# A change to a kernel

A Trainium2 kernel in raw Bass for eight cores. Each change is traced through the code before it is run; then its result is given, and at the end why.

## The inputs

The reference program's inputs, by name, type and shape, before any split over the cores:

~~~text
x: float32 [8, 1024, 128]
adj: int32 [1024, 1024]
L0_gnn_Wq: float32 [128, 128]
L0_gnn_bq: float32 [128]
L0_gnn_Wk: float32 [128, 128]
L0_gnn_bk: float32 [128]
L0_gnn_Wv: float32 [128, 128]
L0_gnn_bv: float32 [128]
L0_gnn_Wo: float32 [128, 128]
L0_gnn_bo: float32 [128]
L0_gnn_gamma: float32 [128]
L0_gnn_beta: float32 [128]
L1_gnn_W: float32 [128, 128]
L1_gnn_a: float32 [256, 1]
L2_gnn_wq: float32 [128, 128]
L2_gnn_bq: float32 [128]
L2_gnn_wk: float32 [128, 128]
L2_gnn_bk: float32 [128]
L2_gnn_wv: float32 [128, 128]
L2_gnn_bv: float32 [128]
L2_gnn_wo: float32 [128, 128]
L2_gnn_bo: float32 [128]
L3_gnn_W: float32 [8, 128, 16]
L3_gnn_a_src: float32 [8, 16]
L3_gnn_a_dst: float32 [8, 16]
L3_gnn_beta_tilde: float32 []
L3_gnn_W_out: float32 [128, 128]
~~~

## The kernel

This version passes the check below. Parts that the changes do not touch are left out, as marked.

~~~python
from contextlib import ExitStack
import numpy as np
import concourse.bass as bass
from concourse import mybir
F32 = mybir.dt.float32
F32R = mybir.dt.float32r
BF16 = mybir.dt.bfloat16
I32 = mybir.dt.int32
ACT = mybir.ActivationFunctionType
ALU = mybir.AluOpType
AX = mybir.AxisListType
P = 128
B, N, D = 8, 1024, 128
T = N // P
HALF = 512
NH = N // HALF
H0, DH0 = 4, 32
H3, DH3 = 8, 16
SLOT3 = 32
SCALE = 1.0 / float(np.sqrt(DH0))
E_HI, E_LO = float(np.exp(10.0)), float(np.exp(-10.0))
BIG = 1e38
FLOOR = -1e30
ALPHA = 0.2
PRIOR_EPS = 1e-6
LN_EPS = 1e-5
EXP_AND_LN = 6
RING = 6
UNITS0 = 2 * NH * T
CHUNKS0 = NH * T
CAPPED = range(7, 28, 4)
O0_AT = 24
PREPARE_AT = 3
MASK_AHEAD = 3
EDGES_AT = 4
EDGES_EARLY = 3
UNITS2 = T * H0
EARLY_HEADS = 1
WARM = 4
COPY_LAG, T_LAG, VALUES_LAG = 2, 1, 1
PT_RING = 8
CHUNKS3 = H3 * T // 4
REFILL = 3
SHARED = (3, 5, 9, 12)
G0_DONE = 13
FACTORS_SPREAD = (2, 3, 0, 1, 7, 4, 5, 6)
ROW_TILE = 32
FACTORS_KEPT = (3, 7, 2, 6)
def by_gpsimd(n):
    return (2, 3) if n in SHARED else (3,)
POOL_ORDER = [(n, k) for n in range(CHUNKS3) for k in by_gpsimd(n)]
VECTOR_ORDER = [(0, 2), (1, 2), (0, 0), (0, 1), (1, 0), (1, 1)]
# ... lines 53 to 57 left out
def tiles_until(order, n):
    return 1 + max(at for at, (m, _) in enumerate(order) if m <= n)
WQ, WK, WV, WO = 0, 1, 2, 3
WOUT3 = 8
MATRICES = ["L0_gnn_Wq", "L0_gnn_Wk", "L0_gnn_Wv", "L0_gnn_Wo", "L2_gnn_wq", "L2_gnn_wk", "L2_gnn_wv",
            "L2_gnn_wo", "L3_gnn_W_out"]
COLS = ["L0_gnn_bq", "L0_gnn_bk", "L2_gnn_bq", "L2_gnn_bk"]
ROWS = ["L0_gnn_bv", "L0_gnn_bo", "L0_gnn_gamma", "L0_gnn_beta", "L2_gnn_bv", "L2_gnn_bo",
        "L1_gnn_a", "L3_gnn_a_src", "L3_gnn_a_dst"]
SQUARE = len(MATRICES)
BV0, BO0, GAMMA, BETA, BV2, BO2, A1, _, A3_SRC, A3_DST = range(10)
SIGNALS = (
# ... lines 70 to 86 left out
    def __init__(self, eng, sem):
        self.eng, self.sem, self.n = eng, sem, 0
    def __call__(self, ins):
        self.n += 1
        ins.then_inc(self.sem, 1)
        self.eng.wait_ge(self.sem, self.n)
def blocks(ap):
    return ap.rearrange("p (t d) -> p t d", d=P)
def spread(ap, n):
    return ap.unsqueeze(2).broadcast_to((ap.shape[0], ap.shape[1], n))
def repeat(ap, n):
    return ap.unsqueeze(1).broadcast_to((ap.shape[0], n, ap.shape[1]))
def build(nc, a, out):
    with ExitStack() as ctx:
        def sb(name, shape, dt=F32):
            return ctx.enter_context(nc.sbuf_tensor(name, shape, dt))
        def sem(name):
            return ctx.enter_context(nc.semaphore(name))
# ... lines 105 to 115 left out
        ident = sb("ident", [P, P])
# ... lines 117 to 122 left out
        pick_q = sb("pick_q", [P, H0, 6, DH0], F32R)
        amax = sb("amax", [P, 8])
        xin = sb("xin", [P, N])
        xs = sb("xs", [P, N])
        hn = sb("hn", [P, N])
# ... lines 128 to 135 left out
        empty_row = mask_free[0:1, N:2 * N]
        scratch = pair[:, 1, :]
        cn3 = hn[:]
        v3 = sb("v3", [P, T, H3, SLOT3])
        bnst = sb("bnst", [P, T, 6])
        mv = sb("mv", [P, T, 2])
        veps, lnv, isd, nwt, rstd = (sb(n, [P, T]) for n in ("veps", "lnv", "isd", "nwt", "rstd"))
        dmax1 = sb("dmax1", [P, 2])
        small1 = sb("small1", [P, 4, T])
        small2 = sb("small2", [P, 3, UNITS2])
        dm1, c1, d1, rz1 = (small1[:, i, :] for i in range(4))
        v1 = pair[:].rearrange("p a (t c) -> p (a t) c", c=256)
        tiles1 = [ring[:, i, :] for i in range(RING)] + [xin[:], vn[:]]
# ... lines 149 to 158 left out
        with nc.sbuf_tensor("kq0", [P, 2, N], F32) as kq0:
            k0T, q0T = kq0[:, 0, :], kq0[:, 1, :]
        with (nc.sbuf_tensor("parts", [P, 4, N], F32R) as parts,
              nc.sbuf_tensor("stacks", [P, 2 * H0, N], F32R) as stacks):
# ... lines 163 to 167 left out
        psum = ctx.enter_context(nc.psum_tensor("psum", [P, 3, N], F32))
        acc = ctx.enter_context(nc.psum_tensor("acc", [P, NH, HALF], F32))
        def slot0(u):
            return (u if u < O0_AT else u + 1) % 3
        slot = [psum[:, i, :] for i in range(3)]
        def cap(u):
            return pair[:, 0, CAPPED.index(u) % 2 * HALF:(CAPPED.index(u) % 2 + 1) * HALF]
        def stack_at(i, h, of_q):
            return slot[(2 + 2 * h + of_q) % 3][:, i * HALF:(i + 1) * HALF]
        def stacked(i, h):
            return i * H0 + h + 1
        def tile3(n, k):
            if k in by_gpsimd(n):
                return pool_ring3[POOL_ORDER.index((n, k)) % len(pool_ring3)]
            return ring3[VECTOR_ORDER.index((n, k)) % len(ring3)]
# ... lines 183 to 189 left out
        S = {name: sem(name) for name in SIGNALS.split()}
# ... lines 191 to 194 left out
        def _(sp):
            for i in range(NH):
                cs = slice(i * HALF, (i + 1) * HALF)
                sp.dma_start(xin[:, cs], a["x"][:, cs]).then_inc(S[f"x_in{i}"], 16)
            sp.wait_ge(S["x_in1"], 16)
            for c in range(T):
                sp.dma_start(edge[:, c, :].bitcast(I32), a["adjT"][c * P:(c + 1) * P, :]).then_inc(adjT_in[c], 16)
            sp.dma_start(wT[:, 4:SQUARE, :], a["matrices"][:, 4:SQUARE, :]).then_inc(S["weights_in"], 16)
            sp.dma_start(w1[:, 0:P], a["L1_gnn_W"]).then_inc(S["weights_in"], 16)
            sp.dma_start(w3[:, 0:P], a["L3_gnn_W"]).then_inc(S["weights_in"], 16)
            sp.dma_start(beta3[:, 0:1], a["L3_gnn_beta_tilde"].broadcast_to((P, 1))).then_inc(S["weights_in"], 16)
            for c in range(T):
                if c >= 2:
                    sp.wait_ge(S["maskN_ready"], c - 1)
                sp.dma_start(adj_stage[:, c % 2, :].bitcast(I32),
                             a["adj"][c * P:(c + 1) * P, :]).then_inc(adj_in[c % 2], 16)
            for i in range(NH):
                cs = slice(i * HALF, (i + 1) * HALF)
                sp.wait_ge(S["x_done"], i + 1)
                sp.dma_start(out[:, cs], xs[:, cs]).then_inc(S["x_stored"], 16)
            sp.wait_ge(S["x_stored"], NH * 16)
        n_weights = 16 * 4
        @block.gpsimd
        def _(pool):
            pool.memset(ident[:], 0.0).then_inc(S["pool_link"], 1)
            pool.wait_ge(S["pool_link"], 1)
            pool.affine_select(out=ident[:], in_=ident[:], compare_op=ALU.not_equal, fill=1.0, base=0,
                               pattern=[[-1, P]], channel_multiplier=1).then_inc(S["pool_link"], 1)
            pool.memset(ones[:], 1.0)
            pool.memset(onesB[:], 1.0)
            pool.memset(pick_k[:].bitcast(F32), 0.0)
            pool.memset(pick_q[:].bitcast(F32), 0.0).then_inc(S["pool_link"], 1)
            pool.wait_ge(S["pool_link"], 3)
            pool.tensor_copy(identB[:], ident[:])
            for picked, at in ((pick_k, 1), (pick_k, 3), (pick_q, 2), (pick_q, 3)):
                last = pool.tensor_copy(picked[:, :, at, :], ident[:].rearrange("p (h f) -> p h f", h=H0))
            last.then_inc(S["consts"], 1)
            pool.wait_ge(S["hT_psum"], 2)
            pool.tensor_scalar(hn[:], hn[:], 0.0, None, ALU.max).then_inc(S["pool_link"], 1)
            pool.wait_ge(S["pool_link"], 4)
            pool.wait_ge(S["rows_in"], 16)
            pool.tensor_tensor(blocks(hn[:]), blocks(hn[:]), repeat(rows[:, BO0, :], T), ALU.add)
            pool.tensor_tensor(blocks(xin[:]), blocks(xin[:]), repeat(rows[:, BETA, :], T),
                               ALU.add).then_inc(S["biased"], 1)
            def upper_bound(u):
                half, c = u // 2 // T, u // 2 % T
                if half == 0:
                    pool.wait_ge(S["mask0_ready"], c + 1)
                if CAPPED.index(u) >= 2:
                    pool.wait_ge(S["p0_ready"], CAPPED[CAPPED.index(u) - 2] + 1)
                pool.tensor_scalar(cap(u), maskB[:, c, half * HALF:(half + 1) * HALF], E_HI, E_LO, ALU.add,
                                   ALU.max).then_inc(S["cap_ready"], 1)
            for m in range(CHUNKS0):
                for u in (2 * m + 4, 2 * m + 5):
                    if u in CAPPED:
                        upper_bound(u)
                if m % T and m < CHUNKS0 - 1:
                    half = slice(m // T * HALF, (m // T + 1) * HALF)
                    pool.wait_ge(S["ctx0_read"], m + 1)
                    if m % T > 1:
                        pool.wait_ge(S["ctx0_added"], m - m // T - 1)
                    pool.tensor_tensor(ctx0[:, half], ctx0[:, half], part0[:, m % 2, :],
                                       ALU.add).then_inc(S["ctx0_added"], 1)
            pool.wait_ge(S["s0_ready"], UNITS0)
            for c in range(T):
                if c == 1:
                    pool.wait_ge(S["h_ready"], 6)
                pool.wait_ge(adj_in[c % 2], 16 * (c // 2 + 1))
                pool.tensor_scalar(maskB[:, c, :], adj_stage[:, c % 2, :].bitcast(I32), 0.0, -BIG, ALU.is_equal,
                                   ALU.mult).then_inc(S["maskN_ready"], 1)
            pool.wait_ge(S["maskN_ready"], T)
            pool.memset(v3[:], 0.0).then_inc(S["v3_zero"], 1)
            pool.wait_ge(S["h_ready"], 6)
            pool.tensor_tensor(blocks(xs[:]), blocks(xs[:]), repeat(rows[:, BO2, :], T),
                               ALU.add).then_inc(S["biased"], 1)
            for c in range(T):
                pool.wait_ge(S["g_ready"], c + 1)
                pool.tensor_tensor(edge[:, c, :], edge[:, c, :], mask1[:, c, :], ALU.mult).then_inc(S["edge_ready"], 1)
            pool.wait_ge(S["edge_ready"], T)
            for n in range(CHUNKS3):
                for k in by_gpsimd(n):
                    tile = tile3(n, k)
                    pool.wait_ge(S["t3_ready"], POOL_ORDER.index((n, k)) + 1)
                    pool.tensor_tensor(tile, tile, edge[:, n % T, :], ALU.mult).then_inc(S["p3_pool"], 1)
        @block.tensor
        def _(pe):
            mm = nc.tensor.matmul
            def transpose_blocks(dst, src):
                for t in range(T):
                    last = nc.tensor.transpose(dst[:, t * P:(t + 1) * P], src[:, t * P:(t + 1) * P], ident[:])
                return last
            def transpose_half(dst, src, i):
                for t in range(i * T // 2, (i + 1) * T // 2):
                    last = nc.tensor.transpose(dst[:, t * P:(t + 1) * P], src[:, t * P:(t + 1) * P], ident[:])
                return last
            def keep_clock(dst, products):
                for _ in range(products):
                    mm(dst, ident[:], ident[:], start=True, stop=True)
            def h_transposed(layer, i, dst):
                pe.wait_ge(S["h_ready"], 2 * layer + i + 1)
                transpose_half(dst, hx, i).then_inc(S["hT_psum"], 1)
            def project_T(layer, dst, w, i):
                pe.wait_ge(S["hT_ready"], 2 * layer + i + 1)
                return mm(dst[:, i * HALF:(i + 1) * HALF], w, hT[:, i * HALF:(i + 1) * HALF],
                          start=True, stop=True)
            def project_rows(dst, lhs, w, i):
                for t in range(i * T // 2, (i + 1) * T // 2):
                    last = mm(dst[:, t * P:(t + 1) * P], lhs[:, t * P:(t + 1) * P], w, start=True, stop=True)
                return last
            def project_values(k):
                for i in range(2):
                    last = project_rows(acc[:].rearrange("p i c -> p (i c)"), hT, wT[:, 4 * k + WV, :], i)
                last.then_inc(S["v_psum"], 1)
# ... lines 308 to 321 left out
            def first_projections():
                values = acc[:].rearrange("p i c -> p (i c)")
                h_transposed(0, 0, slot[2])
                pe.wait_ge(S["weights0_in"], 2 * 16)
                for i in range(NH):
                    project_T(0, slot[0], wT[:, WK, :], i).then_inc(S["k_psum"], 1)
                    project_T(0, slot[1], wT[:, WQ, :], i).then_inc(S["q_psum"], 1)
                    if i == 0:
                        h_transposed(0, 1, slot[2])
                    last = project_rows(values, hT, wT[:, WV, :], i)
                last.then_inc(S["v_psum"], 1)
            def queries_keys():
                for i in range(NH):
                    h_transposed(2, i, slot[2])
                    if i == 1:
                        stack_heads(0, range(EARLY_HEADS, H0))
                    project_T(2, slot[0], wT[:, 4 + WK, :], i).then_inc(S["k_psum"], 1)
                    project_T(2, slot[1], wT[:, 4 + WQ, :], i).then_inc(S["q_psum"], 1)
                    if i == 0:
                        keep_clock(slot[2][:, HALF:HALF + P], WARM)
                        stack_heads(0, range(EARLY_HEADS))
                project_values(1)
                stack_heads(1)
            def layer0():
                def scores(n):
                    half, c = n // T, n % T
                    cols_q = slice(half * HALF, (half + 1) * HALF)
                    if 2 * n == O0_AT + 2:
                        pe.wait_ge(S["o0_read"], 1)
                    if n >= 1:
                        pe.wait_ge(S["e0_done"], 2 * n if 2 * n == O0_AT else 2 * n - 1)
                    dst = [slot[slot0(2 * n + h // 2)][:, h % 2 * HALF:(h % 2 + 1) * HALF] for h in range(H0)]
                    for h in range(H0):
                        hs = slice(h * DH0, (h + 1) * DH0)
                        last = mm(dst[h], k0T[hs, c * P:(c + 1) * P], q0T[hs, cols_q],
                                  start=True, stop=2 * n + h // 2 in CAPPED)
                    if half == 0:
                        pe.wait_ge(S["mask0_ready"], c + 1)
                    for u in (2 * n, 2 * n + 1):
                        if u in CAPPED:
                            continue
                        for i in range(2):
                            last = mm(dst[u % 2 * 2 + i], identB[:], maskB[:, c, cols_q], start=False, stop=True)
                        last.then_inc(S["s0_ready"], 2 if u + 1 in CAPPED else 1)
                def values(m):
                    c = m % T
                    pe.wait_ge(S["p0_ready"], 2 * m + 2)
                    if m == 0:
                        pe.wait_ge(S["v_ready"], 1)
                    for k, read, done in ((1, "z0_read", "z0_done"), (0, "ctx0_read", "pv0_done")):
                        if m >= 1:
                            pe.wait_ge(S[read], m)
                        for h in range(H0):
                            lhs = vn[:, c * P + h * DH0:c * P + (h + 1) * DH0] if k == 0 else ones[:, 0:DH0]
                            last = mm(acc[h * DH0:(h + 1) * DH0, k, :], lhs,
                                      ring[:, (2 * m + h // 2) % RING, (h % 2) * HALF:(h % 2 + 1) * HALF],
                                      start=True, stop=True)
                        last.then_inc(S[done], 1)
                pe.wait_ge(S["k0_ready"], NH)
                pe.wait_ge(S["q0_ready"], NH)
                for n in range(CHUNKS0):
                    scores(n)
                    if 2 * n + 2 == O0_AT:
                        pe.wait_ge(S["ctx0_added"], T - 1)
                        pe.wait_ge(S["ctx0_read"], T)
                        pe.wait_ge(S["e0_done"], O0_AT - 2)
                        project_rows(slot[O0_AT % 3], ctx0, wT[:, WO, :], 0).then_inc(S["o0_psum"], 1)
                    if n:
                        values(n - 1)
                values(CHUNKS0 - 1)
                pe.wait_ge(S["ctx0_read"], CHUNKS0)
                pe.wait_ge(S["ctx0_added"], CHUNKS0 - NH - 1)
                for t in range(T // 2, T):
                    bs, of_half = slice(t * P, (t + 1) * P), slice(t * P - HALF, (t + 1) * P - HALF)
                    mm(slot[0][:, bs], ctx0[:, bs], wT[:, WO, :], start=True, stop=False)
                    last = mm(slot[0][:, bs], part0[:, (CHUNKS0 - 1) % 2, of_half], wT[:, WO, :],
                              start=False, stop=True)
                last.then_inc(S["o0_psum"], 1)
# ... lines 400 to 430 left out
                def scores(w):
                    blk, h = w // H0, w % H0
                    if w >= 2:
                        pe.wait_ge(S["nm2_ready"], w - 1)
                    for i in range(NH):
                        cs = slice(i * HALF, (i + 1) * HALF)
                        last = mm(slot[1 - w % 2][:, cs], qs[:, h, blk * P:(blk + 1) * P], ks[:, h, cs],
                                  start=True, stop=True)
                    last.then_inc(S["s2_ready"], 1)
                def transposed(w):
                    pe.wait_ge(S["p2_ready"], w + 1)
                    for i, copied in enumerate(("t2_even", "t2_odd")):
                        if w:
                            pe.wait_ge(S[copied], w)
                        transpose_half(slot[2], ring[:, w % RING, :], i).then_inc(S["t2_psum"], 1)
# ... lines 446 to 471 left out
                def degrees(i):
                    for c in range(T):
                        last = mm(slot[2][0:1, i * HALF:(i + 1) * HALF], onesB[:],
                                  mask1[:, c, i * HALF:(i + 1) * HALF], start=(c == 0), stop=(c == T - 1))
                    last.then_inc(S["degree_psum"], 1)
# ... lines 477 to 507 left out
                def row_factor(h, dst, i, group):
                    rs, cs = slice(group * ROW_TILE, (group + 1) * ROW_TILE), slice(i * HALF, (i + 1) * HALF)
                    at = group * ROW_TILE + h
                    return mm(dst[i], ident[rs, at:at + 1].broadcast_to((ROW_TILE, P)), tB[rs, cs],
                              start=True, stop=True)
                def row_factors(heads, dsts):
                    for at, (h, dst) in enumerate(zip(heads, dsts)):
                        for i in range(NH):
                            last = row_factor(h, dst, i, (2 * at + i) % 4)
                        last.then_inc(S["r3_psum"], 1)
# ... lines 518 to 574 left out
        def _(act):
            link = Links(act, S["act_link"])
            go = nc.scalar.activation
            act.dma_start(wT[:, 0:4, :], a["matrices"][:, 0:4, :]).then_inc(S["weights0_in"], 16)
            with nc.allow_non_contiguous_dma("a few columns, once"):
                act.dma_start(cols[:], a["columns"]).then_inc(S["weights0_in"], 16)
            act.add_instruction(mybir.InstLoadActFuncSet(act_func_set_id=EXP_AND_LN,
                                                         name=nc.get_next_instruction_name(),
                                                         engine=mybir.EngineType.Activation))
            isds = [0]
            def inverse_deviation(i):
                ts = slice(i * T // 2, (i + 1) * T // 2)
                isds[0] += 1
                act.wait_ge(S["var_ready"], isds[0])
                link(go(lnv[:, ts], veps[:, ts], ACT.Ln))
                go(isd[:, ts], lnv[:, ts], ACT.Exp, scale=-0.5).then_inc(S["isd_ready"], 1)
            def h_transposed(layer, halves=range(2), at=0):
                for i in halves:
                    act.wait_ge(S["hT_psum"], 2 * layer + i + 1)
                    cs = slice(i * HALF, (i + 1) * HALF)
                    src = acc[:, i, :] if layer == 1 else slot[at][:, cs]
                    go(hT[:, cs], src, ACT.Relu, accum_out=hsum[:, i:i + 1]).then_inc(S["hT_ready"], 1)
            def keys0(i):
                cs = slice(i * HALF, (i + 1) * HALF)
                act.wait_ge(S["k_psum"], i + 1)
                go(k0T[:, cs], slot[0][:, cs], ACT.Identity, bias=cols[:, 1:2]).then_inc(S["k0_ready"], 1)
            def upper_parts(i):
                cs = slice(i * HALF, (i + 1) * HALF)
                act.wait_ge(S["k_psum"], NH + i + 1)
                go(k_parts[:, 0, cs], slot[0][:, cs], ACT.Identity, bias=cols[:, 3:4]).then_inc(S["k_hi"], 1)
                act.wait_ge(S["q_psum"], NH + i + 1)
                go(q_parts[:, 0, cs], slot[1][:, cs], ACT.Identity, bias=cols[:, 2:3]).then_inc(S["q_hi"], 1)
            def stacked_keys(i, heads=range(H0)):
                cs = slice(i * HALF, (i + 1) * HALF)
                for h in heads:
                    act.wait_ge(S["stack_psum"], 2 * stacked(i, h) - 1)
                    go(ks[:, h, cs], stack_at(i, h, 0), ACT.Copy).then_inc(S["k_stacked"], 1)
            def softplus():
                act.wait_ge(S["beta_e"], 1)
                link(go(beta3[:, 1:2], beta3[:, 1:2], ACT.Exp, scale=-1.0))
                go(beta3[:, 1:2], beta3[:, 1:2], ACT.Ln, bias=1.0).then_inc(S["beta_ready"], 1)
            def layer0():
                def weights(u):
                    act.wait_ge(S["s0_ready"], u + 1)
                    if u >= RING:
                        act.wait_ge(S["pv0_done"], (u - RING) // 2 + 1)
                    go(ring[:, u % RING, :], slot[slot0(u)], ACT.Exp, scale=SCALE).then_inc(S["e0_done"], 1)
                def inverse_sums(m):
                    act.wait_ge(S["z0_done"], m + 1)
                    if m >= 2:
                        act.wait_ge(S["ctx0_read"], m - 1)
                    go(rzs[:, m % 2, :], acc[:, 1, :], ACT.Ln).then_inc(S["z0_read"], 1)
                    act.wait_ge(S["z0_read"], m + 1)
                    go(rzs[:, m % 2, :], rzs[:, m % 2, :], ACT.Exp, scale=-1.0).then_inc(S["rz0_ready"], 1)
                def edge_mask(c):
                    act.wait_ge(S["edge_relu"], c + 1)
                    go(mask1[:, c, :], edge[:, c, :], ACT.Sign).then_inc(S["mask1_ready"], 1)
                for n in range(CHUNKS0):
                    if n >= 2:
                        inverse_sums(n - 2)
                    weights(2 * n)
                    if EDGES_AT < n <= EDGES_AT + T:
                        edge_mask(n - EDGES_AT - 1)
                    if n == PREPARE_AT + 1:
                        softplus()
                    if n == O0_AT // 2 + 2:
                        inverse_deviation(0)
                    weights(2 * n + 1)
                inverse_sums(CHUNKS0 - 2)
                inverse_deviation(0)
                inverse_sums(CHUNKS0 - 1)
            def edge_powers(chunks):
                for c in chunks:
                    act.wait_ge(S["mask1_ready"], c + 1)
                    link(go(edge[:, c, :], edge[:, c, :], ACT.Ln, scale=amax[:, 3:4], bias=amax[:, 4:5]))
                    go(edge[:, c, :], edge[:, c, :], ACT.Exp, scale=beta3[:, 2:3]).then_inc(S["g_ready"], 1)
            def layer1():
                edge_powers(range(1, EDGES_EARLY))
                act.wait_ge(S["s1_shifted"], 1)
                go(tB[:, 0:HALF], tA[:, 0:HALF], ACT.Exp, scale=-(1 - ALPHA)).then_inc(S["r1_ready"], 1)
                act.wait_ge(S["dm1_ready"], 1)
                go(c1, dm1, ACT.Exp, scale=1 - ALPHA)
                go(d1, dm1, ACT.Exp, scale=ALPHA).then_inc(S["c1_ready"], 1)
                act.wait_ge(S["s1_shifted"], 2)
                go(tB[:, HALF:N], tA[:, HALF:N], ACT.Exp, scale=-(1 - ALPHA)).then_inc(S["r1_ready"], 1)
                edge_powers(range(EDGES_EARLY, T))
                def negative(i):
                    cs = slice(i * HALF, (i + 1) * HALF)
                    act.wait_ge(S["neg1_ready"], i + 1)
                    go(tC[:, cs], tC[:, cs], ACT.Exp).then_inc(S["e1_ready"], 1)
                negative(0)
                inverse_deviation(0)
                h_transposed(2, [0], at=2)
                negative(1)
                upper_parts(0)
                inverse_deviation(1)
                stacked_keys(0, range(EARLY_HEADS))
                h_transposed(2, [1], at=2)
                stacked_keys(0, range(EARLY_HEADS, H0))
                upper_parts(1)
            def layer2():
                def weights(w):
                    act.wait_ge(S["nm2_ready"], w + 1)
                    go(ring[:, w % RING, :], ring[:, w % RING, :], ACT.Exp, scale=-1.0,
                       bias=nm2[:, w:w + 1], accum_out=z2[:, w:w + 1]).then_inc(S["p2_ready"], 1)
                def copy_odd(w):
                    act.wait_ge(S["t2_psum"], 2 * w + 2)
                    if w >= PT_RING:
                        act.wait_ge(S["pv2_done"], (w - PT_RING) // H0 + 1)
                    go(pT[w % PT_RING][:, HALF:N], slot[2][:, HALF:N], ACT.Copy).then_inc(S["t2_odd"], 1)
# ... lines 685 to 688 left out
                for w in range(UNITS2 - COPY_LAG, UNITS2):
                    copy_odd(w)
                for i in range(2):
                    cs = slice(i * HALF, (i + 1) * HALF)
                    act.wait_ge(S["rzT2_psum"], i + 1)
                    go(tC[:, cs], slot[0][:, cs], ACT.Copy).then_inc(S["rzT2_ready"], 1)
                for i in range(2):
                    inverse_deviation(i)
                act.wait_ge(S["nm2_ready"], UNITS2)
                for i in range(2):
                    cs = slice(i * HALF, (i + 1) * HALF)
                    act.wait_ge(S["degree_psum"], i + 1)
                    go(empty_row[:, cs], slot[2][0:1, cs], ACT.Relu, scale=-1.0,
                       bias=1.0).then_inc(S["empty_ready"], 1)
            def layer3():
                for i in range(2):
                    cs = slice(i * HALF, (i + 1) * HALF)
                    act.wait_ge(S["s3_shifted"], i + 1)
                    go(tB[:, cs], tA[:, cs], ACT.Exp, scale=-(1 - ALPHA)).then_inc(S["r3_ready"], 1)
                act.wait_ge(S["dm3_ready"], 1)
                go(c3, dm3, ACT.Exp, scale=1 - ALPHA)
                go(d3, dm3, ACT.Exp, scale=ALPHA).then_inc(S["c3_ready"], 1)
                def keep_factors(h, src):
                    act.wait_ge(S["r3_psum"], FACTORS_SPREAD.index(h) + 1)
                    go(fac3[h], src, ACT.Copy).then_inc(S["fac3_ready"], 1)
# ... lines 714 to 742 left out
                    act.wait_ge(S["cT3_psum"], i + 1)
                    go(tA[:, cs], slot[2][:, cs], ACT.Copy).then_inc(S["cT3_ready"], 1)
            act.wait_ge(S["x_in1"], 16)
            act.dma_start(rows[:].rearrange("p r c -> p (r c)"),
                          a["rows"].broadcast_to((P, (A3_DST + 1) * P))).then_inc(S["rows_in"], 16)
            for i in range(NH):
                inverse_deviation(i)
                h_transposed(0, [i], at=2)
                if i == 0:
                    act.wait_ge(S["weights0_in"], 2 * 16)
            for i in range(NH):
                keys0(i)
            layer0()
            h_transposed(1, [0])
            inverse_deviation(1)
            inverse_deviation(1)
            act.wait_ge(S["beta_e"], 2)
            act.wait_ge(S["adjf"], 1)
            edge_powers(range(1))
            h_transposed(1, [1])
            layer1()
            stacked_keys(1)
            layer2()
            h_transposed(3)
            layer3()
        @block.vector
        def _(v):
            link = Links(v, S["dve_link"])
            isds = [0]
            def half_blocks(i):
                return range(T) if i is None else range(i * T // 2, (i + 1) * T // 2)
            def block_stats(i, src):
                for t in half_blocks(i):
                    last = v.bn_stats(bnst[:, t, :], src[:, t * P:(t + 1) * P])
                link(last)
            def norm_stats(i, src):
                block_stats(i, src)
                half_stats(i)
            def half_stats(i):
                ts = half_blocks(i)
                for t in ts:
                    last = v.bn_aggr(mv[:, t, :], bnst[:, t, :])
                link(last)
                cs = slice(ts[0], ts[-1] + 1)
                v.tensor_scalar(veps[:, cs], mv[:, cs, 1], LN_EPS, None, ALU.add).then_inc(S["var_ready"], 1)
            def inverse_std(i):
                ts = half_blocks(i)
                cs = slice(ts[0], ts[-1] + 1)
                isds[0] += 1
                v.wait_ge(S["isd_ready"], isds[0])
                link(v.tensor_tensor(nwt[:, cs], isd[:, cs], isd[:, cs], ALU.mult))
                link(v.scalar_tensor_tensor(out=nwt[:, cs], in0=nwt[:, cs], scalar=-0.5, in1=veps[:, cs],
                                            op0=ALU.mult, op1=ALU.mult))
                link(v.scalar_tensor_tensor(out=rstd[:, cs], in0=nwt[:, cs], scalar=1.5, in1=isd[:, cs],
                                            op0=ALU.add, op1=ALU.mult))
            def norm_apply(i, dst, src):
                inverse_std(i)
                for t in half_blocks(i):
                    bs = slice(t * P, (t + 1) * P)
                    last = v.tensor_scalar(dst[:, bs], src[:, bs], mv[:, t, 0:1], rstd[:, t:t + 1],
                                           ALU.subtract, ALU.mult)
                return last
            def values(k):
                v.wait_ge(S["v_psum"], k + 1)
                if k == 0:
                    v.wait_ge(S["rows_in"], 16)
                v.tensor_tensor(blocks(vn[:]), blocks(acc[:].rearrange("p i c -> p (i c)")),
                                repeat(rows[:, (BV0, BV2)[k], :], T), ALU.add).then_inc(S["v_ready"], 1)
            def layer0_mask(c):
                v.wait_ge(adjT_in[c], 16)
                v.tensor_scalar(maskB[:, c, :], edge[:, c, :].bitcast(I32), 0.0, -BIG, ALU.is_equal,
                                ALU.mult).then_inc(S["mask0_ready"], 1)
            def queries0(i):
                cs = slice(i * HALF, (i + 1) * HALF)
                v.wait_ge(S["weights0_in"], 2 * 16)
                v.wait_ge(S["q_psum"], i + 1)
                v.tensor_scalar(q0T[:, cs], slot[1][:, cs], cols[:, 0:1], None, ALU.add).then_inc(S["q0_ready"], 1)
            def lower_parts(i):
                cs = slice(i * HALF, (i + 1) * HALF)
                for parts, src, col, hi, done in ((k_parts, slot[0], 3, "k_hi", "k_split"),
                                                  (q_parts, slot[1], 2, "q_hi", "q_split")):
                    v.wait_ge(S[hi], i + 1)
                    v.scalar_tensor_tensor(out=parts[:, 1, cs], in0=src[:, cs], scalar=cols[:, col:col + 1],
                                           in1=parts[:, 0, cs].bitcast(F32), op0=ALU.add,
                                           op1=ALU.subtract).then_inc(S[done], 1)
            def stacked_queries(i, heads=range(H0)):
                cs = slice(i * HALF, (i + 1) * HALF)
                for h in heads:
                    v.wait_ge(S["stack_psum"], 2 * stacked(i, h))
                    v.tensor_copy(qs[:, h, cs], stack_at(i, h, 1)).then_inc(S["q_stacked"], 1)
            def edges_as_floats(c):
                v.tensor_scalar(edge[:, c, :], edge[:, c, :].bitcast(I32), 0.0, 0.0, ALU.max, ALU.max,
                                accum_out=largest[:, c:c + 1]).then_inc(S["edge_relu"], 1)
# ... lines 836 to 849 left out
            def softplus_start():
                link(v.tensor_scalar(beta3[:, 1:2], beta3[:, 0:1], -1.0, None, ALU.mult))
                v.tensor_scalar(beta3[:, 3:4], beta3[:, 0:1], 0.0, None, ALU.max)
                link(v.tensor_tensor(beta3[:, 1:2], beta3[:, 1:2], beta3[:, 0:1], ALU.max))
                v.sem_inc(S["beta_e"], 1)
            def softplus_end():
                v.wait_ge(S["beta_ready"], 1)
                v.tensor_tensor(beta3[:, 2:3], beta3[:, 1:2], beta3[:, 3:4], ALU.add).then_inc(S["beta_e"], 1)
            def layer0():
                def clip(u):
                    v.wait_ge(S["e0_done"], u + 1)
                    tile = ring[:, u % RING, :]
                    if u in CAPPED:
                        heads = tile.rearrange("p (h q) -> p h q", h=2)
                        v.wait_ge(S["cap_ready"], CAPPED.index(u) + 1)
                        v.scalar_tensor_tensor(out=heads, in0=heads, scalar=E_LO, in1=repeat(cap(u), 2),
                                               op0=ALU.max, op1=ALU.min).then_inc(S["p0_ready"], 1)
                    else:
                        v.tensor_scalar(tile, tile, E_LO, E_HI, ALU.max, ALU.min).then_inc(S["p0_ready"], 1)
                def scale(m):
                    v.wait_ge(S["rz0_ready"], m + 1)
                    v.wait_ge(S["pv0_done"], m + 1)
                    half = slice(m // T * HALF, (m // T + 1) * HALF)
                    if m % T and m >= 2 and (m - 2) % T:
                        v.wait_ge(S["ctx0_added"], (m - 2) - (m - 2) // T)
                    dst = part0[:, m % 2, :] if m % T else ctx0[:, half]
                    v.tensor_tensor(dst, acc[:, 0, :], rzs[:, m % 2, :], ALU.mult).then_inc(S["ctx0_read"], 1)
                def residual(i):
                    cs = slice(i * HALF, (i + 1) * HALF)
                    v.wait_ge(S["biased"], 1)
                    v.wait_ge(S["o0_psum"], i + 1)
                    link(v.tensor_tensor(tA[:, cs], slot[O0_AT % 3 if i == 0 else 0][:, cs], hn[:, cs], ALU.add))
                    v.sem_inc(S["o0_read"], 1)
                def centre(i):
                    for t in half_blocks(i):
                        bs = slice(t * P, (t + 1) * P)
                        last = v.scalar_tensor_tensor(out=tA[:, bs], in0=tA[:, bs], scalar=mv[:, t, 0:1],
                                                      in1=rows[:, GAMMA, :], op0=ALU.subtract, op1=ALU.mult)
                    link(last)
                def scale_and_add(i):
                    inverse_std(i)
                    for t in half_blocks(i):
                        bs = slice(t * P, (t + 1) * P)
                        last = v.scalar_tensor_tensor(out=xs[:, bs], in0=tA[:, bs], scalar=rstd[:, t:t + 1],
                                                      in1=xin[:, bs], op0=ALU.mult, op1=ALU.add)
                    link(last)
                for n in range(CHUNKS0):
# ... lines 897 to 922 left out
                    if n == EDGES_AT + T:
                        v.wait_ge(S["edge_relu"], T)
                        v.tensor_reduce(amax[:, 0:1], largest[:], AX.X, ALU.max).then_inc(S["amax_t"], 1)
                scale(CHUNKS0 - 2)
                scale(CHUNKS0 - 1)
                norm_apply(0, hx, xs).then_inc(S["h_ready"], 1)
                residual(1)
                v.wait_ge(S["amax_tr"], 1)
                v.tensor_reduce(amax[0:1, 1:2], slot[0][0:1, 0:P], AX.X, ALU.max).then_inc(S["amax_row"], 1)
                norm_stats(1, tA)
                centre(1)
# ... lines 934 to 937 left out
                link(v.reciprocal(amax[:, 3:4], amax[:, 2:3]))
                v.tensor_scalar(amax[:, 4:5], amax[:, 3:4], PRIOR_EPS, None, ALU.mult).then_inc(S["adjf"], 1)
                v.wait_ge(S["d1_psum"], 1)
                v.tensor_reduce(dmax1[:, 0:1], slot[1][:, 0:HALF], AX.X, ALU.max)
                norm_apply(1, hx, xs).then_inc(S["h_ready"], 1)
            def layer1():
                v.wait_ge(S["d1_psum"], 2)
# ... lines 945 to 947 left out
                for i in range(2):
                    cs = slice(i * HALF, (i + 1) * HALF)
                    v.wait_ge(S["s1_psum"], i + 1)
                    v.tensor_scalar(tA[:, cs], slot[2][:, cs], dmax1[:, 0:1], -100.0, ALU.add,
                                    ALU.max).then_inc(S["s1_shifted"], 1)
                v.wait_ge(S["v1_psum"], 1)
                view = psum[:, 0:2, :].rearrange("p s (k c) -> p (s k) c", c=256)
                v.tensor_scalar(dm1, view[:, :, P], dmax1[:, 0:1], None, ALU.subtract).then_inc(S["dm1_ready"], 1)
                v.wait_ge(S["c1_ready"], 1)
                v.tensor_copy(v1[:, :, P], d1)
                v.tensor_tensor(v1[:, :, 0:P], view[:, :, 0:P], spread(d1, P), ALU.mult)
                v.wait_ge(S["r1_ready"], 2)
                for c in range(T):
                    v.wait_ge(S["mask1_ready"], c + 1)
                    v.scalar_tensor_tensor(out=tiles1[c], in0=tB[:], scalar=c1[:, c:c + 1],
                                           in1=mask1[:, c, :], op0=ALU.max, op1=ALU.mult).then_inc(S["p1_ready"], 1)
                for i in range(2):
                    cs, ts = slice(i * HALF, (i + 1) * HALF), slice(i * T // 2, (i + 1) * T // 2)
# ... lines 966 to 978 left out
            def layer2():
                def row_max(w):
                    v.wait_ge(S["s2_ready"], w + 1)
                    v.wait_ge(S["maskN_ready"], w // H0 + 1)
                    if w >= RING:
                        v.wait_ge(S["t2_psum"], 2 * (w - RING + 1))
                    v.tensor_tensor_reduce(out=ring[:, w % RING, :], in0=slot[1 - w % 2], in1=maskB[:, w // H0, :],
                                           scale=-SCALE, scalar=-FLOOR, op0=ALU.add, op1=ALU.min,
                                           accum_out=nm2[:, w:w + 1]).then_inc(S["nm2_ready"], 1)
                def copy_even(w):
                    v.wait_ge(S["t2_psum"], 2 * w + 1)
                    if w >= PT_RING:
                        v.wait_ge(S["pv2_done"], (w - PT_RING) // H0 + 1)
                    v.tensor_copy(pT[w % PT_RING][:, 0:HALF], slot[2][:, 0:HALF]).then_inc(S["t2_even"], 1)
# ... lines 993 to 1014 left out
                for i in range(2):
                    norm_apply(i, hx, xs).then_inc(S["h_ready"], 1)
            def layer3():
                for i in range(2):
# ... lines 1019 to 1022 left out
                v.tensor_scalar(diag3[:], ident[:, 0:H3], dmax3[:, 0:1], None,
                                ALU.mult).then_inc(S["dmax3_ready"], 1)
                v.wait_ge(S["s3_psum"], 1)
                for i in range(2):
                    cs = slice(i * HALF, (i + 1) * HALF)
                    v.tensor_scalar(tA[:, cs], slot[2][:, cs], dmax3[:, 0:1], -100.0, ALU.add,
                                    ALU.max).then_inc(S["s3_shifted"], 1)
                v.wait_ge(S["v3_psum"], 1)
                view = psum[:, 0:2, :].rearrange("p s (k c) -> p (s k) c", c=256)
# ... lines 1032 to 1039 left out
                v.wait_ge(S["c3_ready"], 1)
                v.tensor_scalar(nc3, c3, -1.0, None, ALU.mult).then_inc(S["nc3_ready"], 1)
                v.wait_ge(S["v3_zero"], 1)
                v.tensor_copy(v3[:, :, :, DH3], d3)
                d3w = spread(d3.rearrange("p t h -> p (t h)"), DH3).rearrange("p (t h) f -> p t h f", h=H3)
                v.tensor_tensor(v3[:, :, :, 0:DH3], view[:, :, 0:P].rearrange("p t (h f) -> p t h f", h=H3), d3w,
                                ALU.mult).then_inc(S["v3_ready"], 1)
                def normalise(g, i):
                    ts = half_blocks(i)
                    ws = slice(4 * ts[0], 4 * ts[-1] + 4)
                    nat = sums3_nat[g].rearrange("p (w c) -> p w c", c=SLOT3)
                    link(v.reciprocal(rz3[:, g, ws], nat[:, ws, DH3]))
                    dst = blocks(cn3)[:, ts[0]:ts[-1] + 1, g * 64:g * 64 + 64]
                    return v.tensor_tensor(dst.rearrange("p t (h f) -> p t h f", h=4),
                                           nat[:, ws, 0:DH3].rearrange("p (t h) f -> p t h f", h=4),
                                           spread(rz3[:, g, ws], DH3).rearrange("p (t h) f -> p t h f", h=4), ALU.mult)
                for at, (n, k) in enumerate(VECTOR_ORDER):
# ... lines 1057 to 1066 left out
                    v.scalar_tensor_tensor(out=tile3(n, k), in0=slot[k], scalar=c3[:, c, h:h + 1],
                                           in1=edge[:, c, :], op0=ALU.max, op1=ALU.mult).then_inc(S["p3_ready"], 1)
                    if (n, k) == (CHUNKS3 - 1, 1):
                        v.wait_ge(S["on3_psum"], 1)
# ... lines 1071 to 1075 left out
                for i in range(2):
                    cs = slice(i * HALF, (i + 1) * HALF)
                    v.wait_ge(S["o3_psum"], i + 1)
                    v.tensor_tensor(xs[:, cs], xs[:, cs], slot[0][:, cs], ALU.add).then_inc(S["x_done"], 1)
            v.wait_ge(S["x_in0"], 16)
            norm_stats(0, xin)
            v.wait_ge(S["x_in1"], 16)
            block_stats(1, xin)
            norm_apply(0, hx, xin).then_inc(S["h_ready"], 1)
            half_stats(1)
            norm_apply(1, hx, xin).then_inc(S["h_ready"], 1)
            queries0(0)
            layer0_mask(0)
            queries0(1)
            values(0)
            layer0()
# ... lines 1092 to 1112 left out
def kernel(**inputs):
# ... lines 1114 to 1117 left out
    aps = {name: nc.dram_tensor(f"in_{name}", value.shape, mybir.dt.from_np(value.dtype), kind="ExternalInput").ap()
           for name, value in per_core[0].items()}
    out = nc.dram_tensor("out_0", (P, N), F32, kind="ExternalOutput").ap()
# ... lines 1121 to 1126 left out
~~~

## The check

Each version is built for the chip and then run in the instruction-level simulator with its race detector on. The run must end, and the outputs must be finite and agree with the reference within bounds. A version can fail by a data race, a semaphore race, a deadlock, NaN or inf, wrong values, a read of memory that it has not written, or a refusal by the build. The simulator fills memory that was never written with NaN and refuses most reads of bytes that still belong to an earlier tile.

## Change 1, to the kernel above

~~~diff
--- before.py
+++ after.py
@@ -139,7 +139,7 @@
         v3 = sb("v3", [P, T, H3, SLOT3])
         bnst = sb("bnst", [P, T, 6])
         mv = sb("mv", [P, T, 2])
-        veps, lnv, isd, nwt, rstd = (sb(n, [P, T]) for n in ("veps", "lnv", "isd", "nwt", "rstd"))
+        rstd, minus_half = (sb(n, [P, T]) for n in ("rstd", "minus_half"))
         dmax1 = sb("dmax1", [P, 2])
         small1 = sb("small1", [P, 4, T])
         small2 = sb("small2", [P, 3, UNITS2])
@@ -216,22 +216,31 @@
         n_weights = 16 * 4
         @block.gpsimd
         def _(pool):
-            pool.memset(ident[:], 0.0).then_inc(S["pool_link"], 1)
-            pool.wait_ge(S["pool_link"], 1)
-            pool.affine_select(out=ident[:], in_=ident[:], compare_op=ALU.not_equal, fill=1.0, base=0,
-                               pattern=[[-1, P]], channel_multiplier=1).then_inc(S["pool_link"], 1)
+            link = Links(pool, S["pool_link"])
+            isds = [0]
+            def inverse_deviation(i):
+                ts = slice(i * T // 2, (i + 1) * T // 2)
+                isds[0] += 1
+                pool.wait_ge(S["var_ready"], isds[0])
+                link(pool.tensor_scalar(rstd[:, ts], mv[:, ts, 1], LN_EPS, None, ALU.add))
+                pool.tensor_tensor(rstd[:, ts], rstd[:, ts], minus_half[:, ts],
+                                   ALU.pow).then_inc(S["isd_ready"], 1)
+            link(pool.memset(ident[:], 0.0))
+            link(pool.affine_select(out=ident[:], in_=ident[:], compare_op=ALU.not_equal, fill=1.0, base=0,
+                                    pattern=[[-1, P]], channel_multiplier=1))
+            pool.memset(minus_half[:], -0.5)
             pool.memset(ones[:], 1.0)
             pool.memset(onesB[:], 1.0)
             pool.memset(pick_k[:].bitcast(F32), 0.0)
-            pool.memset(pick_q[:].bitcast(F32), 0.0).then_inc(S["pool_link"], 1)
-            pool.wait_ge(S["pool_link"], 3)
+            link(pool.memset(pick_q[:].bitcast(F32), 0.0))
             pool.tensor_copy(identB[:], ident[:])
             for picked, at in ((pick_k, 1), (pick_k, 3), (pick_q, 2), (pick_q, 3)):
                 last = pool.tensor_copy(picked[:, :, at, :], ident[:].rearrange("p (h f) -> p h f", h=H0))
             last.then_inc(S["consts"], 1)
+            for i in range(2):
+                inverse_deviation(i)
             pool.wait_ge(S["hT_psum"], 2)
-            pool.tensor_scalar(hn[:], hn[:], 0.0, None, ALU.max).then_inc(S["pool_link"], 1)
-            pool.wait_ge(S["pool_link"], 4)
+            link(pool.tensor_scalar(hn[:], hn[:], 0.0, None, ALU.max))
             pool.wait_ge(S["rows_in"], 16)
             pool.tensor_tensor(blocks(hn[:]), blocks(hn[:]), repeat(rows[:, BO0, :], T), ALU.add)
             pool.tensor_tensor(blocks(xin[:]), blocks(xin[:]), repeat(rows[:, BETA, :], T),
@@ -248,6 +257,8 @@
                 for u in (2 * m + 4, 2 * m + 5):
                     if u in CAPPED:
                         upper_bound(u)
+                if m in (O0_AT // 2 - 1, CHUNKS0 - 2):
+                    inverse_deviation(0)
                 if m % T and m < CHUNKS0 - 1:
                     half = slice(m // T * HALF, (m // T + 1) * HALF)
                     pool.wait_ge(S["ctx0_read"], m + 1)
@@ -255,18 +266,24 @@
                         pool.wait_ge(S["ctx0_added"], m - m // T - 1)
                     pool.tensor_tensor(ctx0[:, half], ctx0[:, half], part0[:, m % 2, :],
                                        ALU.add).then_inc(S["ctx0_added"], 1)
+            for i in range(2):
+                inverse_deviation(1)
             pool.wait_ge(S["s0_ready"], UNITS0)
+            pool.wait_ge(S["h_ready"], 4)
             for c in range(T):
                 if c == 1:
+                    for i in range(2):
+                        inverse_deviation(i)
                     pool.wait_ge(S["h_ready"], 6)
                 pool.wait_ge(adj_in[c % 2], 16 * (c // 2 + 1))
                 pool.tensor_scalar(maskB[:, c, :], adj_stage[:, c % 2, :].bitcast(I32), 0.0, -BIG, ALU.is_equal,
                                    ALU.mult).then_inc(S["maskN_ready"], 1)
             pool.wait_ge(S["maskN_ready"], T)
             pool.memset(v3[:], 0.0).then_inc(S["v3_zero"], 1)
-            pool.wait_ge(S["h_ready"], 6)
             pool.tensor_tensor(blocks(xs[:]), blocks(xs[:]), repeat(rows[:, BO2, :], T),
                                ALU.add).then_inc(S["biased"], 1)
+            for i in range(2):
+                inverse_deviation(i)
             for c in range(T):
                 pool.wait_ge(S["g_ready"], c + 1)
                 pool.tensor_tensor(edge[:, c, :], edge[:, c, :], mask1[:, c, :], ALU.mult).then_inc(S["edge_ready"], 1)
@@ -581,13 +598,6 @@
             act.add_instruction(mybir.InstLoadActFuncSet(act_func_set_id=EXP_AND_LN,
                                                          name=nc.get_next_instruction_name(),
                                                          engine=mybir.EngineType.Activation))
-            isds = [0]
-            def inverse_deviation(i):
-                ts = slice(i * T // 2, (i + 1) * T // 2)
-                isds[0] += 1
-                act.wait_ge(S["var_ready"], isds[0])
-                link(go(lnv[:, ts], veps[:, ts], ACT.Ln))
-                go(isd[:, ts], lnv[:, ts], ACT.Exp, scale=-0.5).then_inc(S["isd_ready"], 1)
             def h_transposed(layer, halves=range(2), at=0):
                 for i in halves:
                     act.wait_ge(S["hT_psum"], 2 * layer + i + 1)
@@ -637,11 +647,8 @@
                         edge_mask(n - EDGES_AT - 1)
                     if n == PREPARE_AT + 1:
                         softplus()
-                    if n == O0_AT // 2 + 2:
-                        inverse_deviation(0)
                     weights(2 * n + 1)
                 inverse_sums(CHUNKS0 - 2)
-                inverse_deviation(0)
                 inverse_sums(CHUNKS0 - 1)
             def edge_powers(chunks):
                 for c in chunks:
@@ -663,11 +670,9 @@
                     act.wait_ge(S["neg1_ready"], i + 1)
                     go(tC[:, cs], tC[:, cs], ACT.Exp).then_inc(S["e1_ready"], 1)
                 negative(0)
-                inverse_deviation(0)
                 h_transposed(2, [0], at=2)
                 negative(1)
                 upper_parts(0)
-                inverse_deviation(1)
                 stacked_keys(0, range(EARLY_HEADS))
                 h_transposed(2, [1], at=2)
                 stacked_keys(0, range(EARLY_HEADS, H0))
@@ -692,8 +697,6 @@
                     cs = slice(i * HALF, (i + 1) * HALF)
                     act.wait_ge(S["rzT2_psum"], i + 1)
                     go(tC[:, cs], slot[0][:, cs], ACT.Copy).then_inc(S["rzT2_ready"], 1)
-                for i in range(2):
-                    inverse_deviation(i)
                 act.wait_ge(S["nm2_ready"], UNITS2)
                 for i in range(2):
                     cs = slice(i * HALF, (i + 1) * HALF)
@@ -746,7 +749,6 @@
             act.dma_start(rows[:].rearrange("p r c -> p (r c)"),
                           a["rows"].broadcast_to((P, (A3_DST + 1) * P))).then_inc(S["rows_in"], 16)
             for i in range(NH):
-                inverse_deviation(i)
                 h_transposed(0, [i], at=2)
                 if i == 0:
                     act.wait_ge(S["weights0_in"], 2 * 16)
@@ -754,8 +756,6 @@
                 keys0(i)
             layer0()
             h_transposed(1, [0])
-            inverse_deviation(1)
-            inverse_deviation(1)
             act.wait_ge(S["beta_e"], 2)
             act.wait_ge(S["adjf"], 1)
             edge_powers(range(1))
@@ -768,7 +768,7 @@
         @block.vector
         def _(v):
             link = Links(v, S["dve_link"])
-            isds = [0]
+            stats, isds = [0], [0]
             def half_blocks(i):
                 return range(T) if i is None else range(i * T // 2, (i + 1) * T // 2)
             def block_stats(i, src):
@@ -779,24 +779,15 @@
                 block_stats(i, src)
                 half_stats(i)
             def half_stats(i):
-                ts = half_blocks(i)
-                for t in ts:
+                for t in half_blocks(i):
                     last = v.bn_aggr(mv[:, t, :], bnst[:, t, :])
-                link(last)
-                cs = slice(ts[0], ts[-1] + 1)
-                v.tensor_scalar(veps[:, cs], mv[:, cs, 1], LN_EPS, None, ALU.add).then_inc(S["var_ready"], 1)
-            def inverse_std(i):
-                ts = half_blocks(i)
-                cs = slice(ts[0], ts[-1] + 1)
+                last.then_inc(S["var_ready"], 1)
+                stats[0] += 1
+            def wait_for_rstd():
                 isds[0] += 1
                 v.wait_ge(S["isd_ready"], isds[0])
-                link(v.tensor_tensor(nwt[:, cs], isd[:, cs], isd[:, cs], ALU.mult))
-                link(v.scalar_tensor_tensor(out=nwt[:, cs], in0=nwt[:, cs], scalar=-0.5, in1=veps[:, cs],
-                                            op0=ALU.mult, op1=ALU.mult))
-                link(v.scalar_tensor_tensor(out=rstd[:, cs], in0=nwt[:, cs], scalar=1.5, in1=isd[:, cs],
-                                            op0=ALU.add, op1=ALU.mult))
             def norm_apply(i, dst, src):
-                inverse_std(i)
+                wait_for_rstd()
                 for t in half_blocks(i):
                     bs = slice(t * P, (t + 1) * P)
                     last = v.tensor_scalar(dst[:, bs], src[:, bs], mv[:, t, 0:1], rstd[:, t:t + 1],
@@ -881,13 +872,14 @@
                     link(v.tensor_tensor(tA[:, cs], slot[O0_AT % 3 if i == 0 else 0][:, cs], hn[:, cs], ALU.add))
                     v.sem_inc(S["o0_read"], 1)
                 def centre(i):
+                    v.wait_ge(S["var_ready"], stats[0])
                     for t in half_blocks(i):
                         bs = slice(t * P, (t + 1) * P)
                         last = v.scalar_tensor_tensor(out=tA[:, bs], in0=tA[:, bs], scalar=mv[:, t, 0:1],
                                                       in1=rows[:, GAMMA, :], op0=ALU.subtract, op1=ALU.mult)
                     link(last)
                 def scale_and_add(i):
-                    inverse_std(i)
+                    wait_for_rstd()
                     for t in half_blocks(i):
                         bs = slice(t * P, (t + 1) * P)
                         last = v.scalar_tensor_tensor(out=xs[:, bs], in0=tA[:, bs], scalar=rstd[:, t:t + 1],
@@ -1080,9 +1072,8 @@
             v.wait_ge(S["x_in0"], 16)
             norm_stats(0, xin)
             v.wait_ge(S["x_in1"], 16)
-            block_stats(1, xin)
+            norm_stats(1, xin)
             norm_apply(0, hx, xin).then_inc(S["h_ready"], 1)
-            half_stats(1)
             norm_apply(1, hx, xin).then_inc(S["h_ready"], 1)
             queries0(0)
             layer0_mask(0)
~~~

### Trace

1. The hunks, in order.
- Buffers: `veps, lnv, isd, nwt` go. `minus_half` [P, T] comes and `rstd` stays.
- Pool head: `pool_link` passes through `Links`. `inverse_deviation` moves here (waits `var_ready`, reads `mv`, writes `rstd`, increments `isd_ready`). A memset of `minus_half` and two calls (0, 1) are added.
- Pool layer 0 loop: call (0) at m = 11 and m = 14, before the `ctx0` add. After the loop, (1) twice.
- Pool mask loop: new wait `h_ready` 4, and calls 0, 1 at c == 1. The later `h_ready` 6 wait goes. Calls 0, 1 follow the `xs` bias.
- Activation: all ten calls go.
- Vector: `half_stats` increments `var_ready` from its last `bn_aggr`, the Newton step goes, `centre` waits `var_ready`, and the start runs both halves of statistics first.

2. Do counts and halves match? The old Activation order was 0,1; 0 (n = 14), 0; 1,1; 0,1; 0,1. The Pool order is 0,1; 0 (m = 11), 0 (m = 14); 1,1; 0,1; 0,1. Both have ten calls with identical halves. `isds[0] += 1` runs to 10 on Pool, and the vector's consumers keep their places. Each semaphore has one incrementing engine in the printed code.

3. Is `minus_half` written before it is read? `pool.memset(minus_half[:], -0.5)` precedes `link(pool.memset(pick_q...))`, whose wait stands before the first call. The Trainium skill's "GPSIMD Engine Reference" says consecutive Pool instructions are no barrier between cores. Here a core reads only its own partitions, and the link wait also stands between. The intermediate `rstd` sum is linked before the `pow`. `pool_link` counts are 1 (memset), 2 (select), 3 (`pick_q`), 4 and 5 (two sums), 6 (`hn` relu). `Links` counts them itself.

4. Are the operands legal? `mv[:, ts, 1]` is SBUF fp32 with step 2, 4 elements, and `rstd` and `minus_half` are [128, 4] in SBUF. No PSUM operand goes to Pool. `pow` takes variance + 1e-5, which is positive, to -0.5, so the value is the inverse deviation and finite. Whether the build takes `ALU.pow` in a Pool `tensor_tensor` is not stated by the Trainium skill; this remains a residual risk.

5. Does the vector engine read `mv` too soon now that its link is gone? First trip: `bn_aggr` on t = 0..3 gives `var_ready` 1, Pool gives `isd_ready` 1, and `norm_apply(0)` waits for it. Half 1 uses value 2. In `centre`, `v.wait_ge(S["var_ready"], stats[0])` follows `norm_stats`, so `mv` has landed. `bn_aggr` itself still follows `link(last)` of `block_stats`. The RAW edges are all present.

6. Can Pool overwrite `rstd` or the vector overwrite `mv` while in use? Call 3 waits `var_ready` 3, whose increment comes from aggregates behind the initial `norm_apply(0)` and several linked vector operations. Call 4 follows `scale_and_add(0)`, which ends in `link(last)`. A new aggregate in a half comes after the vector waited for the preceding `isd_ready` of that half, which is after Pool's read of `mv`. Calls 7 and 8 come after all of layer 1's vector work; calls 9 and 10 after layer 2's. No unordered pair appears.

7. Can call 3, at m = 11, deadlock? First u = 26, 27: `upper_bound(27)` waits `p0_ready` 20 and fills `cap_ready` 6, all before the call. Adds m = 1..7 give `ctx0_added` 7, and m = 9, 10 give 9. PE after scores(11) needs `ctx0_added` 7, `ctx0_read` 8 and `e0_done` 22, so `o0_psum` 1 can come. The vector's `scale(12)` needs 10 - 1 = 9, present. `scale(13)` needs 11 - 1 = 10, the add blocked behind the call. Is `scale(13)` ahead of the third statistic? That call is in left-out lines. The old Activation waited `var_ready` 3 at n = 14 and issued `inverse_sums(13)` only at n = 15, while `scale(13)` needs `rz0_ready` 14. As that version ran, the statistic stands ahead of `scale(13)`. No cycle.

8. Call 4 at m = 14: adds through m = 13 give 7 + 5 = 12. `scale(14)` needs 12 - 1 = 11 and `scale(15)` needs 13 - 1 = 12, both present. PE's final wait is 16 - 2 - 1 = 13, the add after the call. Does statistic 4 need that? The old Activation held `inverse_sums(15)` behind it, and `residual(1)` comes after `norm_apply(0, hx, xs)`, so statistic 4 precedes the need. The add then gives 13, `o0_psum` 2 follows, and calls 5 and 6 can be met.

9. The mask loop. c = 0 now waits `h_ready` 4, reached at the end of the vector's `layer0`. Printed waits on `maskN_ready` are SP's adjacency loads, `row_max` in layer 2 and Pool's own, none before that point. At c == 1, calls 7 and 8 wait for layer 1's statistics, which precede `h_ready` 6, the wait already standing there. That same wait, earlier on Pool's queue, covers the `xs` bias whose own wait was removed.

10. Calls 9 and 10 now stand before the `edge` products, after `biased` 2. If something before layer 2's last statistics waited for `edge_ready`, this would hang. Printed consumers of the products are in layer 3 (`p3_ready` tiles and Pool's own products). Layer 2's tail is left out, so this is not fully closed. A reuse of `mask1` that had its order through `edge_ready` keeps it.

11. Removed Activation waits. At n = 14, `weights(29)` still waits `s0_ready` 30 and `pv0_done` 12. `inverse_sums(15)` waits `z0_done` 16 and `ctx0_read` 14. `h_transposed` waits `hT_psum`, `upper_parts` waits `k_psum`/`q_psum`, and `stacked_keys` waits `stack_psum`. The `empty_row` write keeps `nm2_ready` 32 and `degree_psum`. PSUM reads therefore keep producer waits. One order is weaker: head 0 of `ks` no longer stands behind Activation's own wait for statistic 8. Where `ks` overlaps other storage is in left-out lines, and no printed line shows a reader there.

12. Does the vector lose an order it had through Activation's `isd_ready`? Its printed writes after those points go to `hx` and `xs`, which Activation does not read in printed lines. Shared `tB` and `tC` values have `r1_ready`, `e1_ready` and `rzT2_ready`. The reordered start issues statistics for half 1 before `norm_apply(0)`, on disjoint `mv` columns. Nothing fails here.

13. Weighing: no certain fault was found. The riskiest new access is Pool's write of the shared `rstd`, closed by `pool.wait_ge(S["var_ready"], isds[0])`; the tightest wait is m = 11, closed by the `ctx0_added` counts. Left over are `pow` on Pool, the `edge_ready` order in layer 2 and lost transitive orders in unseen lines. The forecast is a pass.

Verdict before the run: it passes the check (chance of passing: 77 in 100).

### Result

The version passed the check. It also gave the right result on a Trainium2 chip.

## Why change 1 passed

A near version failed with a data race:

~~~text
RaceCondition: Single-core race (core 0)
READ(hn) without proper synchronization with prior op WRITE(hn) which is Pool instruction #22, but this READ is only synchronized with Pool instructions through #21.
Prior Instruction I-114 :  PL TensorScalarPtr wait:S[hT_psum]>=2 out=[dt.float32@hn_set:[[1024, 128], [1, 1024]]] in=[dt.float32@hn_set:[[1024, 128], [1, 1024]], 0] op0=AluOpType.max reverse0=False op1=AluOpType.bypass reverse1=False apply_transpose=False is_tensor_scalar_addr=False is_scalar_tensor_tensor=False is_tensor_tensor_scan=False negate_second_output=False  update:S[pool_link]++1
[cut]
~~~

From that version to this one:

~~~diff
--- before.py
+++ after.py
@@ -241,6 +241,5 @@
                 inverse_deviation(i)
             pool.wait_ge(S["hT_psum"], 2)
-            pool.tensor_scalar(hn[:], hn[:], 0.0, None, ALU.max).then_inc(S["pool_link"], 1)
-            pool.wait_ge(S["pool_link"], 4)
+            link(pool.tensor_scalar(hn[:], hn[:], 0.0, None, ALU.max))
             pool.wait_ge(S["rows_in"], 16)
             pool.tensor_tensor(blocks(hn[:]), blocks(hn[:]), repeat(rows[:, BO0, :], T), ALU.add)
@@ -770,5 +769,5 @@
         def _(v):
             link = Links(v, S["dve_link"])
-            isds = [0]
+            stats, isds = [0], [0]
             def half_blocks(i):
                 return range(T) if i is None else range(i * T // 2, (i + 1) * T // 2)
@@ -784,4 +783,5 @@
                     last = v.bn_aggr(mv[:, t, :], bnst[:, t, :])
                 last.then_inc(S["var_ready"], 1)
+                stats[0] += 1
             def wait_for_rstd():
                 isds[0] += 1
@@ -873,4 +873,5 @@
                     v.sem_inc(S["o0_read"], 1)
                 def centre(i):
+                    v.wait_ge(S["var_ready"], stats[0])
                     for t in half_blocks(i):
                         bs = slice(t * P, (t + 1) * P)
~~~

Three `pool_link` increments precede the two early `inverse_deviation` calls: `ident` memset, `affine_select` and `pick_q` memset. The calls' linked `tensor_scalar` sums make 4 and 5, so the `hn` relu makes 6. A fixed `pool.wait_ge(S["pool_link"], 4)` is then already met before the relu completes. The following bias add reads `hn`, which the relu writes. `link(pool.tensor_scalar(hn[:], hn[:], 0.0, None, ALU.max))` keeps this right, because `Links` increments `n` and waits for exactly that value, 6.

The near version kept the fixed 4. Its message names the prior write as I-114, the relu, Pool instruction #22, and says that the READ is synchronized only through #21. The reader is not printed; it is likely the next `tensor_tensor` on `hn`. The repair also adds `v.wait_ge(S["var_ready"], stats[0])` in `centre`, which orders the read of `mv` behind `bn_aggr`; the printed message does not speak of `mv`. In the kernel before the change the same constant was sound, since the relu was the fourth increment. The rule comes from the code's counts and the message.

The other main risk is a cycle through Pool at m = 11 and m = 14. Nine and twelve `ctx0_added` increments precede those calls. `scale(12)` needs 9, and `scale(14)` and `scale(15)` need 11 and 12. The vector reaches `scale(13)`, which needs 10, only after the third statistics, because the old Activation order required that.

The trace in hindsight. The forecast was right. Step 3 decided it: it counts `pool_link` to 6 at the `hn` relu, though it does not say that a fixed 4 would be stale; steps 7 and 8 close the cycle.

Step 6, "Calls 7 and 8 come after all of layer 1's vector work; calls 9 and 10 after layer 2's", is false. Each layer's `norm_apply` waits in `wait_for_rstd` for those calls, so it follows them.

Step 12, "Its printed writes after those points go to `hx` and `xs`", is false. `residual(1)` writes `tA`, and `amax` is written too; Activation reads them behind `s1_shifted` and `adjf`.

Step 11, "One order is weaker", counts too few. `weights(29)` and `inverse_sums(13)` on Activation also no longer stand behind its own wait for statistic 3; the waits on their own buffers remain.

Steps 6 and 10 to 12 lean partly on left-out lines. The result settles the doubt on `ALU.pow` on Pool, in build and on chip, and the simulated run found no hang or lost order.

To carry over. When linked instructions are added ahead of a wait with a fixed count on the same semaphore, recount that wait: a stale lower number is already met and orders nothing.
